# A change to a kernel

A Trainium2 kernel in raw Bass. Each change is traced through the code before it is run; then its result is given, and at the end why.

## The inputs

From the reference program:

~~~python
kernel_name = 'mk_xattn_seq_d2_seqx_r4_0f86f0'
~~~

The reference program's inputs, by name, type and shape:

~~~text
x: float32 [4, 512, 512]
ctx_2048: float32 [4, 64, 512]
mask_BxS2_bf1: bool [4, 64]
mask_BxS2_ik0: int32 [4, 64]
L0_xattn_ln1_w: float32 [512]
L0_xattn_ln1_b: float32 [512]
L0_xattn_q_w: float32 [512, 512]
L0_xattn_q_b: float32 [512]
L0_xattn_k_w: float32 [512, 512]
L0_xattn_k_b: float32 [512]
L0_xattn_v_w: float32 [512, 512]
L0_xattn_v_b: float32 [512]
L0_xattn_cproj_w: float32 [512, 512]
L0_xattn_cproj_b: float32 [512]
L0_xattn_ln2_w: float32 [512]
L0_xattn_ln2_b: float32 [512]
L0_xattn_fc_w: float32 [512, 2048]
L0_xattn_fc_b: float32 [2048]
L0_xattn_proj_w: float32 [2048, 512]
L0_xattn_proj_b: float32 [512]
L1_xattn_q_w: float32 [512, 512]
L1_xattn_q_b: float32 [512]
L1_xattn_kv_w: float32 [512, 1024]
L1_xattn_kv_b: float32 [1024]
L1_xattn_out_w: float32 [512, 512]
L1_xattn_out_b: float32 [512]
L1_xattn_postnorm_w: float32 [512]
L1_xattn_mlp_w1: float32 [512, 2048]
L1_xattn_mlp_b1: float32 [2048]
L1_xattn_mlp_w2: float32 [2048, 512]
L1_xattn_mlp_b2: float32 [512]
~~~

## The kernel

This version passes the check below. Parts that the changes do not touch are left out, as marked.

~~~python
from contextlib import ExitStack
import concourse.bass as bass
from concourse import mybir
F32 = mybir.dt.float32
F32R = mybir.dt.float32r
U8 = mybir.dt.uint8
I32 = mybir.dt.int32
ACT = mybir.ActivationFunctionType
ALU = mybir.AluOpType
AX_X = mybir.AxisListType.X
ds = bass.ds
P = 128
B, S, D = 4, 512, 512
C = 64
H, HD = 16, 32
INNER = 4 * D
KT = D // P
TT = S // P
HG = P // HD
G = H // HG
NK = S + C
ROWMASK, ROWMAX = 3 * HD, 3 * HD + 1
# ... lines 23 to 29 left out
PAIRS = HG // 2
ONE = 1
# ... lines 32 to 35 left out
        self.before = mlp_units
NU_MLP = 2 * KT * NGRP
LAYERS = [Layer(0, 0, 0), Layer(1, NU_MLP, 6 * KT)]
STEPS = [(j, t) for j in range(HG) for t in range(TT + 1)]
# ... lines 40 to 74 stand in the diff
FIRST0 = ["C", "T0", "K0", "T1", "K1", "T2", "T3", "Q0", "Q1"]
def results0(first, last):
    p = (lambda *ts: []) if first else (lambda *ts: [f"pO{t}" for t in ts])
# ... lines 78 to 88 left out
def use0(u, kind=None):
# ... lines 90 to 92 left out
def split_by_act(names):
    return [u for u in names if u.lstrip("n")[0] not in "RBO"]
USES, SPLITS = len(BODIES1[False]), len(split_by_act(ORDERS1[False]))
def use1(u, last=False, first=False):
    return FIRST.index(u) if first else len(FIRST) + BODIES1[last].index(u)
def split1(u, last=False, first=False):
    return split_by_act(FIRST).index(u) if first else \
        len(split_by_act(FIRST)) + split_by_act(ORDERS1[last]).index(u)
# ... lines 101 to 114 left out
def at(base, b, per, n):
    return b * per + (base + max(n, 0) + ONE)
def program(nc, x, ctx, mask_bool, mask_int, w, x1, xm, x2, q_parts, k_parts, x_turned, out):
    es = ExitStack()
    with es:
# ... lines 120 to 122 left out
        def sem(name):
            started.append(es.enter_context(nc.semaphore(name)))
            return started[-1]
        bank = [es.enter_context(nc.psum_tensor(f"bank{i}", [P, 512], F32)) for i in range(8)]
        W = sb("W", [P, 4, 2, KT, D], F32R)
        raw = sb("raw", [P, 2, D], F32)
        ident = sb("ident", [P, P], F32)
# ... lines 130 to 136 left out
        rows_ = sb("rows_", [P, 2 * B * C], F32R)
        NR_ATT = (2 * KT * S + 2 * KT * C + 2 * HG * S + 2 * HG * NK + 5 * H * VW
# ... lines 139 to 144 left out
        def cut(arena, sizes):
            o, parts = 0, []
            for n in sizes:
                parts.append(arena[:, o:o + n])
# ... lines 149 to 155 stand in the diff
        pick_last = rows_[3 * HD:3 * HD + HG * TT, :].bitcast(F32)
        xT_, cT_, QS_, KS_, VP_, ph_, pl_ = cut(RA, [
            2 * KT * S, 2 * KT * C, 2 * HG * S, 2 * HG * NK, 5 * H * VW, PRING * S, PRING * S])
        xT = xT_.rearrange("p (h k n) -> p h k n", h=2, k=KT)
        cT = cT_.rearrange("p (h k n) -> p h k n", h=2, k=KT)
        QS = QS_.rearrange("p (s j n) -> p s j n", s=2, j=HG)
        KS = KS_.rearrange("p (s j n) -> p s j n", s=2, j=HG)
        VP = VP_.rearrange("p (t h n) -> p t h n", t=5, h=H)
# ... lines 164 to 174 left out
        tokT = tok_.rearrange("p (k n) -> p k n", k=KT)
# ... lines 176 to 178 left out
        nm_main, nm_ctx, nm = nm_[:, 0:16], nm_[:, 16:32], nm_[:, 32:48]
# ... lines 180 to 223 left out
        pb_full = sem("pb_full")
        pb_free = sem("pb_free")
        act_out = sem("act_out")
# ... lines 227 to 233 stand in the diff
        s_full = sem("s_full")
        p_exp = sem("p_exp")
        p_hi = sem("p_hi")
# ... lines 237 to 253 left out
        x_split = sem("x_split")
# ... lines 255 to 330 left out
        def wait_apart(eng, *waits):
            for sem_, v in waits:
                eng.wait_ge(sem_, v)
            eng.sem_inc(passed, 1)
        block = es.enter_context(nc.Block())
        @block.sync
        def _(sp):
# ... lines 338 to 369 left out
            def attention0():
                src, dst = tokens(x), tokens(x1)
                def residual(b, t):
                    sp.dma_start(res0[:, t:t + 1, :], src[:, ds(b, 1), t:t + 1, :]).then_inc(res_loaded, 16)
                def store(b, t):
                    sp.dma_start(dst[:, ds(b, 1), t:t + 1, :], res0[:, t:t + 1, :]).then_inc(stored, 16)
# ... lines 376 to 399 left out
            def inputs1(nb):
                if not (isinstance(nb, int) and nb == 0):
                    sp.dma_start(tokT, x_turned[ds(nb, 1), :, :, :].rearrange("o p k n -> p (o k) n")).then_inc(x_loaded, 16)
                sp.dma_start(ctok, ctx[ds(nb, 1), :, :].rearrange("o c d -> (o c) d")).then_inc(c_loaded, 16)
            def attention1():
                src, dst = tokens(xm), tokens(x2)
# ... lines 406 to 409 left out
                def stack(nb, c, half, xs=(0, 1)):
                    to = stacked[c % 2][half]
                    heads = slice(2 * half, 2 * half + 2)
                    for x in xs:
                        dst_, src_, order_ = ((QS, q_parts, (0, 0, 1)), (KS, k_parts, (0, 1, 0)))[x]
                        wait_apart(sp, (parted[x][c % 2], at(0, nb, 32, 16 * (c // 2 + 1))))
                        rows_of = src_[c % 2].rearrange("(j p) h n -> p j h n", p=HD)
                        for r, part in enumerate(order_):
                            sp.dma_start(dst_[r * HD:(r + 1) * HD, c % 2, heads, :].bitcast(F32),
                                         rows_of[:, heads, part, :]).then_inc(to, 16)
                    if c < 2 and 1 in xs:
# ... lines 421 to 429 stand in the diff
                    def sums(h):
                        sp.wait_ge(sg_ready, at(0, b, H, h + 1))
                        row = sg[2 * HD:2 * HD + 1, h % 2, :]
                        if h < EARLY:
                            sp.dma_start(s_early[h:h + 1, :], row).then_inc(o_moved[h % 2], 16)
                        else:
                            sp.dma_start(s_last[(h - EARLY) * TT:(h - EARLY + 1) * TT, :],
                                         row.rearrange("o (t n) -> o t n", t=TT)).then_inc(o_moved[h % 2], 16)
# ... lines 438 to 442 left out
                    for c in range(G):
                        nc_ = (c + 2) % G
                        nb = b if c < 2 else b + 1
                        ahead = c < 2 or not last
                        pre = "" if c < 2 else "n"
# ... lines 448 to 455 stand in the diff
                        if c:
                            sums(HG * c - 1)
# ... lines 458 to 476 stand in the diff
                        if ahead:
                            pair(1)
                    sums(H - 1)
                    if last:
                        wait_apart(sp, (p_lo, at(0, b, BSTEP - LO_POOL, BSTEP - LO_POOL)),
# ... lines 482 to 484 left out
                    for t in range(TT):
                        wait_apart(sp, (pb_free, at(0, b, USES, use1(f"O{t}", last) + 1)))
                        sp.dma_start(dst[:, ds(b, 1), t:t + 1, :], tok[:, t:t + 1, :]).then_inc(stored1, 16)
# ... lines 488 to 491 left out
                for c in range(2):
                    sp.wait_ge(pb_free, use1(f"nQ{c}", first=True) + 1 + ONE)
# ... lines 494 to 497 left out
                    sp.wait_ge(pb_free, use1(f"nKC{c}", first=True) + 1 + ONE)
# ... lines 499 to 501 left out
                    if c == 0:
                        for k in range(KT):
# ... lines 504 to 510 stand in the diff
                batch(B - 1, True)
            def first_inputs1():
# ... lines 513 to 518 left out
            def constant_rows1():
                sp.wait_ge(f_full, NGRP * NCH * B + ONE)
                for slot in range(2):
                    for rows_of, n, src in ((QS[ROWMASK:ROWMASK + 1, slot, :, :], S, ones),
                                            (KS[ROWMASK:ROWMASK + 1, slot, :, 0:S], S, zeros),
                                            (KS[ROWMAX:ROWMAX + 1, slot, :, 0:S], S, ones),
# ... lines 525 to 527 left out
            def mlp(L):
# ... lines 529 to 535 left out
                dst = tokens((xm, out)[L.index])
# ... lines 537 to 578 left out
        def _(pool):
            pool.sem_inc(ident_ready, ONE)
            pool.memset(ident[:], 0.0).then_inc(ident_ready, 1)
# ... lines 582 to 594 left out
            pool.wait_ge(zeroed, 4 + HG + ONE)
# ... lines 596 to 619 left out
            def attention_weights(L):
# ... lines 621 to 626 left out
                for i in range(2):
                    first = before + KT + i * 2 * KT
                    def put_kv(u):
# ... lines 630 to 632 left out
                        pair = raw[:, u % 2, :].rearrange("p (n two) -> p two n", two=2)
# ... lines 634 to 640 left out
            def mlp_group_weights(L, g):
# ... lines 642 to 647 left out
                elif g == 0:
                    pool.wait_ge(pb_full, at(0, B - 1, USES, use1("KC3", True) + 1))
                elif g == 1 and L.index == 0:
                    pool.wait_ge(pb0_full, since(B - 1, USES0, use0("O3", REAR) + 1))
                elif g == 1:
                    pool.wait_ge(pb_full, at(0, B - 1, USES, use1("O3", True) + 1))
# ... lines 654 to 665 left out
            def attention0():
# ... lines 667 to 713 left out
                for _ in more:
                    pass
            def attention1():
                def batch(b, last):
                    more = mlp_group_weights(LAYERS[1], 0) if last else None
                    for n in range(BSTEP):
                        m, r = C if STEPS[n % NSTEP][1] == TT else P, n % PRING
                        if lo_by_pool(n):
                            wait_apart(pool, (p_exp, at(0, b, BSTEP, n + 1)))
                            pool.tensor_tensor(pl[0:m, r, :], pf[0:m, r, :], ph[0:m, r, :].bitcast(F32),
                                               ALU.subtract).then_inc(p_lo_pool, 1)
                        elif not hi_by_act(n):
# ... lines 726 to 731 stand in the diff
                        if t >= 0 and at_t == 2:
                            wait_apart(pool, (xres_loaded, at(0, b, 16, 16)))
                            pool.tensor_tensor(tok[:, t, :], tok[:, t, :], brow[:, :], ALU.add).then_inc(xres_biased, 1)
                    if last:
                        for _ in more:
# ... lines 737 to 741 left out
            def weights_lo(i):
                for k in range(KT):
                    pool.wait_ge(w0_hi, KT * (1, 3)[i] + k + 1 + ONE)
                    pool.tensor_tensor(W[:, (0, 3)[i], 1, k, :], first_w[2 + i][:, k, :],
                                       W[:, (0, 3)[i], 0, k, :].bitcast(F32), ALU.subtract).then_inc(w0_qo, 1)
# ... lines 747 to 753 left out
        def _(act):
# ... lines 755 to 772 left out
            def attention0():
# ... lines 774 to 781 left out
                def turned(nb, b, k, kind=None):
# ... lines 783 to 786 left out
                    act.activation(xT0[:, 0, k, :], src[:, :], ACT.Copy).then_inc(in_hi, 1)
                def context(b, kind=None):
                    src = full(b, "C" if kind is None else "nC", kind)
                    act.activation(cT0[:, 0, :, :], src[:, :].rearrange("p (k n) -> p k n", k=KT),
                                   ACT.Copy).then_inc(in_hi, 1)
                def keys_hi(nb, b, kind=None):
# ... lines 793 to 795 left out
                    act.activation(kk[:, 0, :], kf, ACT.Copy).then_inc(kh_ready, 1)
# ... lines 797 to 807 left out
                def q_hi(b, u, kind, of):
                    c = int(u[-1])
                    src = full(b, u, kind)
                    act.wait_ge(s0_full, since(of, 2 * G, 2 * c - 2))
# ... lines 812 to 818 left out
                def p_hi_(b, c):
                    act.wait_ge(o0_full, since(b, G, c - 1))
                    for a in range(PAIRS):
                        act.wait_ge(pt_full, since(b, 2 * G, 2 * c + a + 1))
                        act.activation(PT[:, c % 2, a, 0, :], bank[4 + a][:, :], ACT.Copy).then_inc(pt_hi, 1)
# ... lines 824 to 872 left out
                def weights_hi(i):
                    act.wait_ge(w0_loaded[i], 16 + ONE)
                    for k in range(KT):
                        act.activation(W[:, (1, 2, 0, 3)[i], 0, k, :], first_w[i][:, k, :], ACT.Copy).then_inc(w0_hi, 1)
# ... lines 877 to 896 left out
            def x_out(nb, k):
                act.wait_ge(x_full, KT * nb + k + 1 + ONE)
                src = bank[3 if nb < B - 1 else 2 + k % 2][:, :]
                if nb == 0:
                    act.activation(xT[:, 0, k, :], src, ACT.Copy).then_inc(x_hi, 1)
                else:
# ... lines 903 to 908 left out
                    act.activation(x_stage[nb][k], src, ACT.Copy).then_inc(x_moved, 1)
            def attention1():
                def full(b, u, last, first):
                    n = use1(u, last, first)
                    act.wait_ge(pb_full, at(0, b, USES, n + 1))
                    return bank[n % 2]
                def hi(b, u, last=False, first=False):
                    kind = u.lstrip("n")
                    if kind[0] in "QK":
                        c = int(kind[-1])
                        own = b + 1 if u[0] == "n" and not first else b
                        if not (first and c == 0):
                            wait_apart(act, (parted["QK".index(kind[0])][(c + 1) % 2],
                                             at(0, own, 32, 16 * ((c - 1) // 2 + 1) if c else 0)))
                    if kind[0] == "T":
                        k = int(kind[1:])
                        if k == 0:
                            wait_apart(act, (x_loaded, at(0, b, 16, 16)))
                        act.activation(xT[:, 0, k, :], tokT[:, k, :], ACT.Copy).then_inc(act_out, 1)
                        return
                    src = full(b, u, last, first)
                    if kind == "C":
                        dst, src = cT[:, 0, :, :], src[:, 0:KT * C].rearrange("p (k n) -> p k n", k=KT)
                    elif kind[0] == "V":
                        t = int(kind[1:])
                        if not first:
                            wait_apart(act, (pv_step, at(0, b, BSTEP, BSTEP - TT + t)))
                        m = C if t == TT else P
                        dst, src = VP[0:m, t, :, 0:HD], src[0:m, :].rearrange("p (h d) -> p h d", h=H)
                    elif kind[0] == "Q":
                        act.activation(qt[:, 0, :], src[:, :], ACT.Identity, bias=par("q_b1", int(kind[1:])))\
                            .then_inc(act_out, 1)
                        return
                    else:
                        o, n = (S, C) if kind[1] == "C" else (0, S)
                        act.activation(kt[:, 0, o:o + n], src[:, 0:n], ACT.Identity, bias=par("k_b1", int(kind[-1])))\
# ... lines 945 to 950 stand in the diff
                        before = n - PRING
                        waits = [(s_full, at(0, b, BSTEP, n + 1))]
                        if before < 0:
                            waits += [(p_lo, at(0, b, BSTEP - LO_POOL, 0)), (p_lo_pool, at(0, b, LO_POOL, 0))]
                        elif lo_by_pool(before):
                            waits += [(p_lo_pool, at(0, b, LO_POOL, lo_count(before)))]
                        else:
                            waits += [(p_lo, at(0, b, BSTEP - LO_POOL, lo_count(before)))]
                        if hi_by_act(n):
                            waits += [(pv_step, at(0, b, BSTEP, n - PRING + 1))]
# ... lines 961 to 965 left out
                    def o_out(h):
                        wait_apart(act, (pv_step, at(0, b, BSTEP, (h + 1) * (TT + 1))),
                                   (o_moved[h % 2], at(0, b, 128, 16 * (h // 2))), (o_free, at(0, b, H, h - 1)))
                        act.activation(sg[0:2 * HD + 1, h % 2, :], bank[6 + h % 2][0:2 * HD + 1, :], ACT.Copy)\
# ... lines 970 to 977 stand in the diff
                            h, t = divmod(n - LAG - 1, TT + 1)
                            if t == TT and h >= 0:
                                o_out(h)
                            if last and c == G - 1 and i == OPEN_NORM + 3:
                                sqrt_mlp(LAYERS[1], 0)
                            if i == NSTEP - 1 and NSTEP in at_step:
                                hi(b, at_step[NSTEP], last)
                    def as_hi_(k):
                        if k == 0:
                            wait_apart(act, (pv_step, at(0, b, BSTEP, BSTEP)))
                        wait_apart(act, (pb_free, at(0, b, USES, use1(f"B{k}", last) + 1)))
                        act.activation(AS[0][:, :, k, :], oa[:, k, :].rearrange("p (t n) -> p t n", t=TT),
                                       ACT.Identity, bias=par("v_b1", k)).then_inc(as_hi, 1)
                    if not last:
# ... lines 992 to 995 left out
                        hi(b, "nV2")
                        as_hi_(1)
                        hi(b, "nV3")
                        as_hi_(2)
                        hi(b, "nV4")
                        as_hi_(3)
                    else:
                        o_out(H - 1)
# ... lines 1004 to 1006 left out
                            turned_mlp(LAYERS[1], 0, u, 2 + u % 2)
                        as_hi_(KT - 1)
# ... lines 1009 to 1018 stand in the diff
                    batch(b, False)
                batch(B - 1, True)
# ... lines 1021 to 1062 left out
        def _(dve):
# ... lines 1064 to 1110 left out
            def norm_apply(L, q):
# ... lines 1112 to 1114 left out
                for t in range(HALF):
                    i = HALF * (q % 2) + t
                    dst, src = halves[q][:, t, :], raws[L.index][q][:, t, :]
# ... lines 1118 to 1127 left out
            def split_lo(dst, src, hi, sem_):
                dve.tensor_tensor(dst, src, hi.bitcast(F32), ALU.subtract).then_inc(sem_, 1)
# ... lines 1130 to 1154 left out
            def attention0():
                def turned(nb, k, u, kind=None):
# ... lines 1157 to 1184 left out
                def q_lo(of, u, kind=None):
                    c = int(u[-1])
                    dve.wait_ge(q_hi_ready, at(0, of, G, c + 1))
                    dve.scalar_tensor_tensor(out=qg[:, c % 2, 1, :], in0=bank[use0(u, kind) % 2][:, :],
                                             scalar=par("q_b", c), in1=qg[:, c % 2, 0, :].bitcast(F32),
                                             op0=ALU.add, op1=ALU.subtract).then_inc(pb0_free, 1)
                def less_max(b, c):
                    for u in (2 * c, 2 * c + 1):
# ... lines 1193 to 1197 left out
                        dve.tensor_tensor(ex[:, u % 2, :].rearrange("p (m n) -> p m n", m=8), s_,
                                          mx[:, u % 2, :].unsqueeze(2).to_broadcast([P, 8, C]),
                                          ALU.subtract).then_inc(s0_less, 1)
# ... lines 1201 to 1211 left out
                def o_lo_(b, c, ago=0):
                    dve.wait_ge(o0_hi, since(b, G, c + 1 - G * ago))
                    dve.scalar_tensor_tensor(out=aT[:, 1, c, :], in0=bank[6 + c % 2][:, :],
                                             scalar=par("v_b", c), in1=aT[:, 0, c, :].bitcast(F32),
                                             op0=ALU.add, op1=ALU.subtract).then_inc(o0_lo, 1)
# ... lines 1217 to 1292 left out
                dve.wait_ge(zeroed, 5 + HG + ONE)
                dve.tensor_copy(KM_[0:1, :].rearrange("p (b j n) -> p b j n", b=B, j=HG),
                                kbias[0:1, 0, :].bitcast(F32).rearrange("p (b n) -> p b n", b=B)
                                .unsqueeze(2).to_broadcast([1, B, HG, C])).then_inc(consts, 1)
# ... lines 1297 to 1301 left out
                turned(0, 2, "T2")
                turned(0, 3, "T3")
# ... lines 1304 to 1312 left out
            def x_lo(k):
                dve.wait_ge(x_hi, k + 1 + ONE)
                split_lo(xT[:, 1, k, :], bank[3][:, :], xT[:, 0, k, :], x_moved)
# ... lines 1316 to 1326 stand in the diff
                                 cT[:, 0, :, :], pb_free)
                    elif kind[0] == "V":
                        t = int(kind[1:])
                        m = C if t == TT else P
                        split_lo(VP[0:m, t, :, HD:2 * HD], src[0:m, :].rearrange("p (h d) -> p h d", h=H),
                                 VP[0:m, t, :, 0:HD], pb_free)
                    elif kind[0] == "Q":
                        dve.scalar_tensor_tensor(out=qt[:, 1, :], in0=src[:, :], scalar=par("q_b1", int(kind[1:])),
                                                 in1=qt[:, 0, :].bitcast(F32), op0=ALU.add,
                                                 op1=ALU.subtract).then_inc(pb_free, 1)
                    else:
                        o, n = (S, C) if kind[1] == "C" else (0, S)
                        dve.scalar_tensor_tensor(out=kt[:, 1, o:o + n], in0=src[:, 0:n], scalar=par("k_b1", int(kind[-1])),
                                                 in1=kt[:, 0, o:o + n].bitcast(F32), op0=ALU.add,
                                                 op1=ALU.subtract).then_inc(pb_free, 1)
                def max_step(nb, c, i):
                    j, t = STEPS[i]
                    dve.wait_ge(mm_full, at(0, nb, BSTEP, NSTEP * c + i + 1))
                    if t < TT:
                        dve.tensor_reduce(nm_main[:, TT * j + t:TT * j + t + 1], bank[2 + i % 2][:, :], AX_X, ALU.max,
                                          negate=True).then_inc(mm_free, 1)
                    else:
# ... lines 1349 to 1362 stand in the diff
                            return
                        m, r = C if STEPS[n % NSTEP][1] == TT else P, n % PRING
                        if hi_by_act(n):
                            dve.wait_ge(p_exp, at(0, b, BSTEP, n + 1))
                        else:
                            dve.wait_ge(p_hi, at(0, b, HI_POOL, hi_count(n)))
                        split_lo(pl[0:m, r, :], pf[0:m, r, :], ph[0:m, r, :], p_lo)
                    def o_sum(h):
                        j = h % HG
                        dve.wait_ge(sg_ready, at(0, b, H, h + 1))
                        dve.tensor_tensor(oa[HD * j:HD * j + HD, h // HG, :], bank[6 + h % 2][HD:2 * HD, :],
                                          sg[0:HD, h % 2, :], ALU.add).then_inc(o_free, 1)
                    def inverse(q):
# ... lines 1376 to 1378 left out
                        part = s_early[:, q * P:(q + 1) * P]
                        dve.reciprocal(part, part).then_inc(r_ready, 1)
# ... lines 1381 to 1384 left out
                    def scaled(k):
                        n = use1(f"B{k}", last)
                        if k == KT - 1:
                            dve.wait_ge(o_free, at(0, b, H, H))
                        dve.wait_ge(pb_full, at(0, b, USES, n + 1))
                        dve.tensor_tensor(oa[:, k, :], bank[n % 2][:, :], oa[:, k, :], ALU.mult).then_inc(pb_free, 1)
                    def as_lo_(k):
                        dve.wait_ge(as_hi, at(0, b, KT, k + 1))
                        dve.scalar_tensor_tensor(
                            out=AS[1][:, :, k, :], in0=oa[:, k, :].rearrange("p (t n) -> p t n", t=TT),
                            scalar=par("v_b1", k), in1=AS[0][:, :, k, :].bitcast(F32),
# ... lines 1396 to 1415 stand in the diff
                            if last and c == G - 1:
                                if i == OPEN_NORM:
                                    norm_stats(LAYERS[1], 0)
# ... lines 1419 to 1426 left out
                        for i in (NSTEP, NSTEP + 1):
                            if i in at_step:
                                lo(b, at_step[i], last)
# ... lines 1430 to 1460 left out
                    for t in range(TT):
                        n = use1(f"O{t}", last)
                        dve.wait_ge(pb_full, at(0, b, USES, n + 1))
                        dve.wait_ge(xres_biased, at(0, b, TT, t + 1))
                        dve.tensor_tensor(tok[:, t, :], bank[n % 2][:, :], tok[:, t, :], ALU.add).then_inc(pb_free, 1)
                for u in FIRST[:FIRST.index("nV0")]:
# ... lines 1467 to 1482 stand in the diff
                batch(B - 1, True)
            def mlp(L):
                def batch(b, g, ahead):
                    n0_ = base(L, NGRP * NCH) + g * B * NCH
                    def gelu(i):
# ... lines 1488 to 1492 left out
                        split_lo(gs[:, 1, i, :], gf[:, i % 2, :], gs[:, 0, i, :], g_lo)
# ... lines 1494 to 1546 left out
        def _(pe):
            HL = ((0, 0), (0, 1), (1, 0))
# ... lines 1549 to 1560 left out
            def attention0():
# ... lines 1562 to 1565 left out
                def turn_tokens(nb, b, k, u, kind=None):
                    if k == 0:
                        wait_apart(pe, (tok_normed, at(0, nb, 3, 3)))
                    dst = free(b, u, kind)
# ... lines 1570 to 1572 left out
                def context(nb, b, u, kind=None):
                    wait_apart(pe, (ctx_loaded, at(0, nb, 32, 32)))
                    dst = free(b, u, kind)
# ... lines 1576 to 1578 left out
                def keys(b, i, pre, kind=None):
                    if i == 0:
                        wait_apart(pe, (pb0_free, since(b, USES0, use0(f"{pre}C", kind) + 1)))
                    dst = free(b, f"{pre}K{i}", kind)
# ... lines 1583 to 1590 left out
                def values(b, kind):
                    dst = free(b, "V", kind)
# ... lines 1593 to 1598 left out
                def q_proj(b, u, kind=None):
# ... lines 1600 to 1603 left out
                    dst = free(b, u, kind)
# ... lines 1605 to 1610 left out
                def scores(b, c, q_done):
# ... lines 1612 to 1614 left out
                    for u in (2 * c, 2 * c + 1):
                        pe.wait_ge(s0_less, since(b, 2 * G, u - 1))
                        for i in range(2):
                            dst = bank[2 + u % 2][:, i * HG * C:(i + 1) * HG * C]
# ... lines 1619 to 1625 left out
                def turn(b, c):
# ... lines 1627 to 1645 left out
                def project(b, t, u, kind, ago):
                    if t == 0:
                        wait_apart(pe, (o0_lo, since(b, G, G - G * ago)))
                    dst = free(b, u, kind)
# ... lines 1650 to 1708 left out
                pe.transpose(bank[7][:, 0:NPAR], par_rows, ident[0:NPAR, 0:NPAR]).then_inc(par_turned, 1)
# ... lines 1710 to 1736 left out
            def attention1():
                U = LAYERS[1].before
                def free(b, u, last, first):
                    n = use1(u, last, first)
                    pe.wait_ge(pb_free, at(0, b, USES, n - 1))
                    return bank[n % 2]
                def project(b, u, part, parts, last=False, first=False):
# ... lines 1744 to 1746 left out
                    dst = free(b, u, last, first) if part == 0 else bank[n % 2]
# ... lines 1748 to 1751 left out
                    else:
                        if first:
                            pe.wait_ge(pb_free, use1("nC", first=True) + 1 + ONE)
                            pe.wait_ge(w_lo, U + {"Q": KT, "K": 3 * KT, "V": 5 * KT}[kind[0]] + ONE)
                        elif kind == "Q0":
                            wait_apart(pe, (pb_free, at(0, b, USES, use1("nC", last) + 1)), (x_split, at(0, b, KT, KT)))
                        mine = [(k, a, d) for k in range(KT) for a, d in HL]
                        mine = mine[len(mine) * part // parts:len(mine) * (part + 1) // parts]
                        for k, a, d in mine:
# ... lines 1761 to 1766 left out
                            else:
                                c = int(kind[-1])
                                src, m = (cT, C) if kind[:2] == "KC" else (xT, S)
                                op = pe.matmul(dst[:, 0:m], W[:, "QK".index(kind[0]), a, k, c * P:(c + 1) * P],
                                               src[:, d, k, :], start=start, stop=stop)
                    if part == parts - 1:
                        op.then_inc(pb_full, 1)
                def max_step(nb, c, i):
                    j, t = STEPS[i]
                    if t == 0 and j % 2 == 0:
                        wait_apart(pe, (stacked[c % 2][j // 2], at(0, nb, STACK, stack_count(c))))
                    pe.wait_ge(mm_free, at(0, nb, BSTEP, NSTEP * c + i - 1))
                    if t < TT:
                        pe.matmul(bank[2 + i % 2][:, :], QS[0:ROWMAX, c % 2, j, t * P:(t + 1) * P],
                                  KS[0:ROWMAX, c % 2, j, 0:S], start=True, stop=True).then_inc(mm_full, 1)
                    else:
                        for q in range(TT):
# ... lines 1784 to 1799 stand in the diff
                                  QS[0:ROWMAX + 1, c % 2, j, :], start=True, stop=True).then_inc(s_full, 1)
                    def values(n):
                        j, t = STEPS[n % NSTEP]
                        h = HG * (n // NSTEP) + j
                        m = C if t == TT else P
                        if t == 0:
                            wait_apart(pe, (o_free, at(0, b, H, h - 1)))
                        if lo_by_pool(n):
                            pe.wait_ge(p_lo_pool, at(0, b, LO_POOL, lo_count(n)))
                        else:
                            pe.wait_ge(p_lo, at(0, b, BSTEP - LO_POOL, lo_count(n)))
# ... lines 1811 to 1814 left out
                    def output(t, ks):
                        dst = free(b, f"O{t}", last, False)
# ... lines 1817 to 1823 left out
                        if KT - 1 in ks:
                            op.then_inc(pb_full, 1)
                    def spread_inverse(k):
                        dst = free(b, f"B{k}", last, False)
                        if k in (0, KT - 1):
                            wait_apart(pe, (r_ready, at(0, b, TT + 1, TT + (k == KT - 1))))
                        if k < KT - 1:
                            op = pe.matmul(dst[:, :], pick[:, k * P:(k + 1) * P], s_early, start=True, stop=True)
                        else:
                            for q in range(TT):
                                op = pe.matmul(dst[:, q * P:(q + 1) * P], pick_last[:, q * P:(q + 1) * P], s_last,
                                               start=True, stop=True)
                        op.then_inc(pb_full, 1)
# ... lines 1837 to 1858 stand in the diff
                    values(BSTEP - 3)
                    if not last:
                        project(b, "nV1", 0, 1)
                    values(BSTEP - 2)
                    values(BSTEP - 1)
# ... lines 1864 to 1872 left out
                    else:
                        wait_apart(pe, (mm_free, at(0, b, BSTEP, BSTEP)))
# ... lines 1875 to 1884 left out
                for u in FIRST[:FIRST.index("nV0")]:
                    for k in FIRST_X.get(u, ()):
                        x_turn(B - 1, k)
                    project(0, u, 0, 1, first=True)
# ... lines 1889 to 1899 stand in the diff
                    batch(b, False)
                batch(B - 1, True)
            def mlp(L):
# ... lines 1903 to 1961 left out
                else:
                    pe.wait_ge(pb_free, at(0, B - 1, USES, use1("O3", True) + 1))
# ... lines 1964 to 1987 left out
def kernel(**inputs):
# ... lines 1989 to 2003 left out
    parts = [nc.dram_tensor(n, (2, P, 2, m), F32, kind="Internal").ap() for n, m in (("q_parts", S), ("k_parts", NK))]
# ... lines 2005 to 2008 left out
~~~

## The check

Each version is built for the chip and then run in the instruction-level simulator with its race detector on. The run must end, and the outputs must be finite and agree with the reference within bounds. A version can fail by a data race, a semaphore race, a deadlock, NaN or inf, wrong values, a read of memory that it has not written, or a refusal by the build. The simulator fills memory that was never written with NaN and refuses most reads of bytes that still belong to an earlier tile.

## Change 1, to the kernel above

~~~diff
--- before.py
+++ after.py
@@ -40,35 +40,52 @@
 NSTEP = len(STEPS)
 BSTEP = G * NSTEP
 SCALE0, SCALE1 = HD ** -0.5, 1.0 / HD
-TURN = 17
+TURN = 15
+SHIFT = 5
 OPEN_NORM = 4
 EARLY = H - HG
 LAG = 4
-def max_items(i):
-    return range(max(i - 2, 0) * 10 // 7, min(max(i - 1, 0) * 10 // 7, NSTEP)) if i < 16 else range(0)
+def max_items(c, i, last):
+    if last and c == G - 1:
+        return []
+    if i < SHIFT:
+        return [(c, NSTEP - SHIFT + i)]
+    if last and c == G - 2:
+        return [(c + 1, 2 * (i - SHIFT) + m) for m in range(2)] if i < TURN else []
+    return [(c + 1, i - SHIFT)]
+def max_turns(c, last):
+    if last and c == G - 1:
+        return {}
+    if last and c == G - 2:
+        return {SHIFT: (c, 1), (SHIFT + TURN) // 2: (c + 1, 0), TURN: (c + 1, 1)}
+    return {SHIFT: (c, 1), TURN: (c + 1, 0)}
+def turn_name(c, pair):
+    return f"R{c}{pair}" if c < G else "nR00"
 def fillers(c, last):
     if c < 2:
         names = (f"Q{c + 2}", f"K{c + 2}", f"KC{c + 2}")
     else:
         names = () if last else (f"nQ{c - 2}", f"nK{c - 2}", f"nKC{c - 2}")
     turns = c == 1 and not last
-    spans = ((1, 5), (6, 5), (11, 1)) if turns else ((1, 6), (7, 5), (12, 1))
+    spans = ((0, 4), (6, 3), (9, 1)) if turns else ((0, 4), (6, 6), (12, 2))
     plan = [(s0, n, u) for (s0, n), u in zip(spans, names)]
     if turns:
-        plan += [(s0, 1, f"nT{k}") for k, s0 in enumerate((12, 13, 14, 15))] + [(16, 1, "nC")]
+        plan += [(s0, 1, f"nT{k}") for k, s0 in enumerate((10, 12, 14, 16))] + [(17, 1, "nC")]
     return plan
 def results(last):
     out = []
     for c in range(G):
-        turn = [(TURN + 0.5, 1, f"R{c + 1}")] if c + 1 < G else [] if last else [(TURN + 0.5, 1, "nR0")]
+        turn = [(i + 0.5, 1, turn_name(*of)) for i, of in max_turns(c, last).items()]
         out += [u for _, _, u in sorted(fillers(c, last) + turn)]
     out += [f"B{k}" for k in range(KT)] if last else ["nV0", "nV1", "B0", "nV2", "B1", "nV3", "B2", "nV4", "B3"]
     return out + [f"O{t}" for t in range(TT)]
 FIRST = (["nC", "nQ0", "nK0", "nKC0", "nQ1", "nK1", "nKC1"]
-         + [f"nV{t}" for t in range(TT)] + ["nR0", f"nV{TT}"])
+         + [f"nV{t}" for t in range(TT - 1)] + ["nR00"] + [f"nV{t}" for t in range(TT - 1, TT + 1)])
 def first_max(t, part):
     at = 2 * t + part
-    return range((5 * at + 1) // 2, (5 * (at + 1) + 1) // 2)
+    if t == TT - 1:
+        return range(10 + 3 * part, min(13 + 3 * part, NSTEP - SHIFT))
+    return range((10 * at + 5) // 6, (10 * at + 15) // 6)
 ORDERS1 = {False: results(False), True: results(True)}
 BODIES1 = {last: [u for u in us if u[:2] != "nT"] for last, us in ORDERS1.items()}
 FIRST_X = {"nKC0": (0, 1), "nK1": (2, 3)}
@@ -149,7 +166,7 @@
                 o += n
             return parts
         kbias = rows_[32:33, :].rearrange("p (l n) -> p l n", l=2)
-        nT = rows_[0:H, 0:2 * P].rearrange("p (s n) -> p s n", s=2)
+        nT = rows_[0:H // 2, :].rearrange("p (s a n) -> p s a n", s=2, a=2)
         zeros = rows_[H:H + 1, :].bitcast(F32)
         ones = rows_[33:34, :].bitcast(F32)
         pick = rows_[C:C + EARLY, :].bitcast(F32)
@@ -227,7 +244,7 @@
         act_own = sem("act_own")
         parted = [[sem(f"{x}_parted{i}") for i in range(2)] for x in "qk"]
         stacked = [[sem(f"stacked{i}_{j}") for j in range(2)] for i in range(2)]
-        maxed = [sem("maxed0"), sem("maxed1")]
+        maxed = [[sem(f"maxed{i}_{a}") for a in range(2)] for i in range(2)]
         mm_full = sem("mm_full")
         mm_free = sem("mm_free")
         nm_ready = sem("nm_ready")
@@ -421,9 +438,10 @@
                         sp.dma_start(KS[ROWMASK:ROWMASK + 1, c % 2, heads, S:NK].bitcast(F32),
                                      kbias[0:1, 1, ds(nb * C, C)].bitcast(F32).unsqueeze(1).to_broadcast([1, 2, C]))\
                             .then_inc(to, 16)
-                def max_row(nb, c):
-                    sp.dma_start(QS[ROWMAX:ROWMAX + 1, c % 2, :, :].rearrange("o j (q n) -> o (j q) n", n=P).bitcast(F32),
-                                 nT[:, c % 2, :].bitcast(F32)).then_inc(maxed[c % 2], 16)
+                def max_row(c, pair):
+                    sp.dma_start(QS[ROWMAX:ROWMAX + 1, c % 2, 2 * pair:2 * pair + 2, :]
+                                 .rearrange("o j (q n) -> o (j q) n", n=P).bitcast(F32),
+                                 nT[:, c % 2, pair, :].bitcast(F32)).then_inc(maxed[c % 2][pair], 16)
                 def residual(b):
                     sp.dma_start(tok, src[:, ds(b, 1), :, :]).then_inc(xres_loaded, 16)
                 def batch(b, last):
@@ -448,8 +466,13 @@
                         def pair(half, xs=(0, 1)):
                             wait_apart(sp, (s_full, at(0, b, BSTEP, NSTEP * c + 2 * (TT + 1) * (half + 1))))
                             stack(nb, nc_, half, xs)
+                        turned = max_turns(c, last)
+                        def turned_row(i):
+                            of, pair = turned[i]
+                            wait_apart(sp, (pb_free, at(0, b, USES, use1(turn_name(of, pair), last) + 1)))
+                            max_row(of % G, pair)
                         if last and c == G - 1:
-                            wait_apart(sp, (pb_full, at(0, b, USES, use1(f"R{G - 1}", last) + 1)),
+                            wait_apart(sp, (pb_full, at(0, b, USES, use1(f"R{G - 1}1", last) + 1)),
                                        (parted[0][1], at(0, b, 32, 32)), (parted[1][1], at(0, b, 32, 32)))
                             for q in range(2):
                                 tokens_ahead(LAYERS[1], q)
@@ -458,19 +481,22 @@
                         if c == 2 and not last:
                             wait_apart(sp, (x_split, at(0, b, KT, KT)))
                             residual(b)
+                        if SHIFT in turned:
+                            turned_row(SHIFT)
                         if ahead:
                             wait_apart(sp, (pb_free, at(0, b, USES, use1(f"{pre}Q{nc_}", last) + 1)))
                             parts(0, nb, nc_)
                         sums(HG * c)
+                        if (SHIFT + TURN) // 2 in turned:
+                            turned_row((SHIFT + TURN) // 2)
                         if ahead:
                             pair(0, (0,))
+                        sums(HG * c + 1)
+                        if ahead:
                             wait_apart(sp, (pb_free, at(0, b, USES, use1(f"{pre}KC{nc_}", last) + 1)))
                             parts(1, nb, nc_)
-                        sums(HG * c + 1)
-                        if not (last and c == G - 1):
-                            u = f"R{c + 1}" if c + 1 < G else "nR0"
-                            wait_apart(sp, (pb_free, at(0, b, USES, use1(u, last) + 1)))
-                            max_row(b if c + 1 < G else b + 1, (c + 1) % G)
+                        if TURN in turned:
+                            turned_row(TURN)
                         if ahead:
                             pair(0, (1,))
                         sums(HG * c + 2)
@@ -504,7 +530,7 @@
                             x_store(B - 1, k)
                 for i in range(2):
                     sp.wait_ge(x_stored[i], 16 * (B - 1) * KT // 2 + ONE)
-                sp.wait_ge(pb_free, use1("nR0", first=True) + 1 + ONE)
+                sp.wait_ge(pb_free, use1("nR00", first=True) + 1 + ONE)
                 max_row(0, 0)
                 with sp.Fori(0, B - 1) as b:
                     batch(b, False)
@@ -726,6 +752,13 @@
                             wait_apart(pool, (p_exp, at(0, b, BSTEP, n + 1)), (pv_step, at(0, b, BSTEP, n - PRING + 1)))
                             pool.tensor_scalar(ph[0:m, r, :], pf[0:m, r, :], 1.0, 0.0,
                                                ALU.mult, ALU.add).then_inc(p_hi, 1)
+                        if not last and n // NSTEP == 1:
+                            for s0, _, u in fillers(1, last):
+                                if u[:2] == "nT" and n % NSTEP == s0 + 2:
+                                    k = int(u[2:])
+                                    wait_apart(pool, (act_out, at(0, b, SPLITS, split1(u, last) + 1)))
+                                    pool.tensor_tensor(xT[:, 1, k, :], tokT[:, k, :], xT[:, 0, k, :].bitcast(F32),
+                                                       ALU.subtract).then_inc(x_split, 1)
                         if last and n >= 2 * NSTEP and n % 5 == 0:
                             next(more, None)
                         t, at_t = divmod(n - 3 * NSTEP, TT + 1)
@@ -945,6 +978,11 @@
                             .then_inc(act_out, 1)
                         return
                     act.activation(dst, src, ACT.Copy).then_inc(act_out, 1)
+                def max_turned(b, u, nb, c, pair, last=False, first=False):
+                    n = use1(u, last, first)
+                    wait_apart(act, (pb_full, at(0, b, USES, n + 1)), (pb_free, at(0, b, USES, n)),
+                               (maxed[c % 2][pair], at(0, nb, 32, 16 * (c // 2))))
+                    act.activation(nT[:, c % 2, pair, :], bank[n % 2][0:H // 2, 0:P], ACT.Copy).then_inc(pb_free, 1)
                 def batch(b, last):
                     def exp(n):
                         m, r = C if STEPS[n % NSTEP][1] == TT else P, n % PRING
@@ -970,8 +1008,12 @@
                             .then_inc(sg_ready, 1)
                     for c in range(G):
                         at_step = {s0 + n: u for s0, n, u in fillers(c, last)}
+                        turns = max_turns(c, last)
                         for i in range(NSTEP):
                             n = NSTEP * c + i
+                            if i - 1 in turns:
+                                of, pair = turns[i - 1]
+                                max_turned(b, turn_name(of, pair), b + of // G, of % G, pair, last)
                             exp(n)
                             if i in at_step:
                                 hi(b, at_step[i], last)
@@ -1009,10 +1051,13 @@
                         for u in range(2, 4):
                             turned_mlp(LAYERS[1], 0, u, 2 + u % 2)
                 act.activation(cols[:, NPAR + 3:NPAR + 4], cols[:, NPAR:NPAR + 1], ACT.Exp)
-                for u in split_by_act(FIRST):
+                for u in FIRST:
                     for k in FIRST_X.get(u, ()):
                         x_out(B - 1, k)
-                    hi(0, u, first=True)
+                    if u == "nR00":
+                        max_turned(0, u, 0, 0, 0, first=True)
+                    else:
+                        hi(0, u, first=True)
                 for i in range(2):
                     act.wait_ge(x_stored[i], 16 * (B - 1) * KT // 2 + ONE)
                 with act.Fori(0, B - 1) as b:
@@ -1316,11 +1361,9 @@
             def attention1():
                 def lo(b, u, last=False, first=False):
                     kind = u.lstrip("n")
+                    if kind[0] == "T":
+                        return
                     dve.wait_ge(act_out, at(0, b, SPLITS, split1(u, last, first) + 1))
-                    if kind[0] == "T":
-                        k = int(kind[1:])
-                        split_lo(xT[:, 1, k, :], tokT[:, k, :], xT[:, 0, k, :], x_split)
-                        return
                     src = bank[use1(u, last, first) % 2]
                     if kind == "C":
                         split_lo(cT[:, 1, :, :], src[:, 0:KT * C].rearrange("p (k n) -> p k n", k=KT),
@@ -1349,14 +1392,10 @@
                         dve.tensor_reduce(nm_ctx[:, TT * j:TT * j + TT],
                                           bank[2 + i % 2][:, 0:TT * C].rearrange("p (q n) -> p q n", q=TT),
                                           AX_X, ALU.max, negate=True).then_inc(mm_free, 1)
-                def max_join(nb, c):
-                    dve.wait_ge(mm_free, at(0, nb, BSTEP, NSTEP * (c + 1)))
-                    dve.tensor_tensor(nm, nm_main, nm_ctx, ALU.min).then_inc(nm_ready, 1)
-                def max_turned(b, u, nb, c, last=False, first=False):
-                    n = use1(u, last, first)
-                    dve.wait_ge(pb_full, at(0, b, USES, n + 1))
-                    dve.wait_ge(maxed[c % 2], at(0, nb, 32, 16 * (c // 2)))
-                    dve.tensor_copy(nT[:, c % 2, :], bank[n % 2][0:H, 0:P]).then_inc(pb_free, 1)
+                def max_join(nb, c, pair):
+                    dve.wait_ge(mm_free, at(0, nb, BSTEP, NSTEP * c + NSTEP // 2 * (pair + 1)))
+                    mine = slice(H // 2 * pair, H // 2 * (pair + 1))
+                    dve.tensor_tensor(nm[:, mine], nm_main[:, mine], nm_ctx[:, mine], ALU.min).then_inc(nm_ready, 1)
                 def batch(b, last):
                     def lo_p(n):
                         if n < 0 or lo_by_pool(n):
@@ -1396,20 +1435,17 @@
                             op0=ALU.add, op1=ALU.subtract).then_inc(as_lo, 1)
                     for c in range(G):
                         at_step = {s0 + n + 1: u for s0, n, u in fillers(c, last)}
-                        ahead = not (last and c == G - 1)
-                        nb, nc_ = (b, c + 1) if c + 1 < G else (b + 1, 0)
+                        turns = max_turns(c, last)
                         for i in range(NSTEP):
                             n = NSTEP * c + i
-                            if ahead:
-                                for m in max_items(i):
-                                    max_step(nb, nc_, m)
-                                if i == TURN - 1:
-                                    max_join(nb, nc_)
+                            for of, m in max_items(c, i, last):
+                                max_step(b + of // G, of % G, m)
+                            if i + 1 in turns:
+                                of, pair = turns[i + 1]
+                                max_join(b + of // G, of % G, pair)
                             lo_p(n - 1)
                             if i in at_step:
                                 lo(b, at_step[i], last)
-                            if ahead and i == TURN:
-                                max_turned(b, f"R{nc_}" if c + 1 < G else "nR0", nb, nc_, last)
                             h, t = divmod(n - LAG - 2, TT + 1)
                             if t == TT and h >= 0:
                                 o_sum(h)
@@ -1467,16 +1503,19 @@
                     lo(0, u, first=True)
                     if u == "nKC0":
                         dve.memset(VP[:, :, :, 2 * HD:VW].bitcast(F32), 1.0).then_inc(consts, 1)
-                for t in range(TT):
+                for t in range(TT - 1):
                     for i in first_max(t, 0):
                         max_step(0, 0, i)
                     if t:
                         lo(0, f"nV{t - 1}", first=True)
                     for i in first_max(t, 1):
                         max_step(0, 0, i)
-                max_join(0, 0)
+                max_join(0, 0, 0)
+                lo(0, f"nV{TT - 2}", first=True)
+                for part in range(2):
+                    for i in first_max(TT - 1, part):
+                        max_step(0, 0, i)
                 lo(0, f"nV{TT - 1}", first=True)
-                max_turned(0, "nR0", 0, 0, first=True)
                 lo(0, f"nV{TT}", first=True)
                 with dve.Fori(0, B - 1) as b:
                     batch(b, False)
@@ -1784,16 +1823,17 @@
                             op = pe.matmul(bank[2 + i % 2][:, q * C:(q + 1) * C], QS[0:ROWMAX, c % 2, j, q * P:(q + 1) * P],
                                            KS[0:ROWMAX, c % 2, j, S:NK], start=True, stop=True)
                         op.then_inc(mm_full, 1)
-                def max_turn(b, u, nb, c, last=False, first=False):
+                def max_turn(b, u, nb, c, pair, last=False, first=False):
                     dst = free(b, u, last, first)
-                    wait_apart(pe, (nm_ready, at(0, nb, G, c + 1)))
-                    pe.transpose(dst[0:H, 0:P], nm, ident[:, :]).then_inc(pb_full, 1)
+                    wait_apart(pe, (nm_ready, at(0, nb, 2 * G, 2 * c + pair + 1)))
+                    pe.transpose(dst[0:H // 2, 0:P], nm[:, H // 2 * pair:H // 2 * (pair + 1)], ident[:, :])\
+                        .then_inc(pb_full, 1)
                 def batch(b, last):
                     def scores(n):
                         c, i = divmod(n, NSTEP)
                         j, t = STEPS[i]
-                        if i == 0:
-                            wait_apart(pe, (maxed[c % 2], at(0, b, 32, 16 * (c // 2 + 1))))
+                        if t == 0 and j % 2 == 0:
+                            wait_apart(pe, (maxed[c % 2][j // 2], at(0, b, 32, 16 * (c // 2 + 1))))
                         pe.wait_ge(p_exp, at(0, b, BSTEP, n - 1))
                         m = C if t == TT else P
                         pe.matmul(bank[4 + n % 2][0:m, :], KS[0:ROWMAX + 1, c % 2, j, t * P:t * P + m],
@@ -1837,22 +1877,21 @@
                     for c in range(G):
                         at_step = {s0 + part: (u, part, n) for s0, n, u in fillers(c, last) for part in range(n)
                                    if u[:2] != "nT"}
-                        ahead = not (last and c == G - 1)
-                        nb, nc_ = (b, c + 1) if c + 1 < G else (b + 1, 0)
+                        turns = max_turns(c, last)
                         for i in range(NSTEP):
                             scores(NSTEP * c + i)
-                            if ahead:
-                                for m in max_items(i):
-                                    max_step(nb, nc_, m)
+                            for of, m in max_items(c, i, last):
+                                max_step(b + of // G, of % G, m)
                             if NSTEP * c + i >= LAG:
                                 values(NSTEP * c + i - LAG)
                             if i in at_step:
                                 u, part, n = at_step[i]
                                 project(b, u, part, n, last)
-                            if not ahead and i >= 17:
+                            if last and c == G - 1 and i >= 17:
                                 spread_inverse(i - 17)
-                            if ahead and i == TURN:
-                                max_turn(b, f"R{nc_}" if c + 1 < G else "nR0", nb, nc_, last)
+                            if i in turns:
+                                of, pair = turns[i]
+                                max_turn(b, turn_name(of, pair), b + of // G, of % G, pair, last)
                     values(BSTEP - 4)
                     if not last:
                         project(b, "nV0", 0, 1)
@@ -1889,11 +1928,12 @@
                 pe.wait_ge(consts, 5 + ONE)
                 pe.wait_ge(x_moved, KT * B + ONE)
                 for t in range(TT):
+                    if t == TT - 1:
+                        max_turn(0, "nR00", 0, 0, 0, first=True)
                     for part in range(2):
                         for i in first_max(t, part):
                             max_step(0, 0, i)
                         project(0, f"nV{t}", part, 2, first=True)
-                max_turn(0, "nR0", 0, 0, first=True)
                 project(0, f"nV{TT}", 0, 1, first=True)
                 pe.wait_ge(w_lo, U + 6 * KT + ONE)
                 with pe.Fori(0, B - 1) as b:
~~~

### Trace

1. Inventory, in diff order.
- Constants: TURN 15, SHIFT 5; `max_items`, `max_turns`, `turn_name`, new filler spans, use order, FIRST, `first_max`.
- `nT` becomes 8 rows × 512 of `rows_`; `maxed` becomes 2×2 semaphores.
- SP: `max_row` per pair, three `turned_row` places, sums/parts reordered, "R31", "nR00".
- Pool: takes the `xT[:,1]` splits and `x_split`.
- ACT: takes `max_turned`, which writes `nT` and increments pb_free.
- DVE: loses both of those; `max_join` per pair.
- PE: `max_turn` per pair; `scores` waits at i=0 and i=10.

2. Item schedule (NSTEP=20, BSTEP=80). For ordinary c, steps 0..4 give items 15..19 of c and steps 5..19 give items 0..14 of c+1. In the last batch with c=2, steps 5..14 give two items each, 0..19 of c=3; c=3 issues none. The preloop `first_max` gives 0-1, 2-3, 4, 5-6, 7-8, 9, then 10-12 and 13-14. Each item is issued once, in ascending order, identically on PE and DVE, so the mm_full, mm_free and bank 2/3 parity counts hold.

3. Are the columns of a pair complete at its join? Pair 0 is items 0..9, nm columns 0..7. Its join is at i=14, where item 9 has just been done, and it waits mm_free 20c+10. Pair 1 joins at i=4 after item 19, waiting 20c+20. Last c=2: join (3,0) at i=9 follows item 9, and (3,1) at i=14 follows item 19. nm_ready runs 1 (preloop), then 2 for (0,1), eight per batch; PE waits `2 * c + pair + 1` over 2G. These match.

4. Removing `max_turned` from DVE removes its pb_full wait, which kept the next join from overwriting nm under the transpose. Does anything else order it? Join (c+1,0) at step 14 follows DVE's mm_full wait for item 9, a matmul that PE issues after transpose (c,0). The Trainium skill's tensor-engine page says matmuls start and complete in program order, so the transpose has read nm. Pair 1 is alike: join (3,1) follows item 19, long after turn (2,1) at step 5. Closed.

5. Use order. Plain c: Q in steps 0..3, turn at 5, K 6..11, KC 12..13, turn at 15. c=1 non-last: Q 0..3, turn 5, K 6..8, KC 9, turn 15, nC 17. No turn falls inside a filler span, so pb_full order equals the sorted order. USES = 4·5+1+9+4 = 34, even, so consecutive uses across batches alternate banks 0/1; FIRST has 13 entries and batches start at 13. PE issues nR00 before nV3, as FIRST lists it.

6. pb_free now has two incrementing engines: can an increment from the wrong one satisfy a wait? ACT waits `(pb_free, at(0, b, USES, n))` first, so all earlier uses are freed. The next DVE increment is normally in `lo`, which waits an act_out that ACT raises after its turn; the skill's PSUM page gives ScalarE strict FIFO. Successors: R01→K, R10→Q3, R20→nC, nR00→nV0 (or nV3 in the preloop), all through act_out. In the last batch R21, R30 and R31 are all ACT's, and B0 follows; DVE has waited sg_ready in `o_sum` for heads of c=3 first, raised by ACT much later than R31. The increments are totally ordered.

7. `nT` bytes: 2·2·128 = 512 columns, the width 2·4·64 of `rows_`; rows 0..7 are disjoint from rows 16, 32, 33 and 64 up. What else the left-out lines keep in rows 0..7 is not printed. ACT waits `maxed[c % 2][pair]` at 16·(c//2) before overwriting, so the prior DMA has read. The DMA merges j stride 512 with q stride 128 into 8 rows, matching nm column TT·j+t. The transpose [128,8]→[8,128] and the ACT copy from PSUM partitions 0..7 are legal.

8. maxed counts: [0][0] gets one increment in the preloop, then c=1 in each batch and c=3 in each batch but the last; batch b, c=0 needs 32b+16, present. [0][1] gets c=0 and c=2 in the batch. Scores wait at j=0 and j=2. Row 97 of QS that pair (c,·) overwrites was read by scores of c-2, earlier in PE order than the transpose SP's pb_free wait rests on.

9. Does the Pool split race? Pool at c=1, n%20 = 12, 14, 16, 18 waits act_out of nT0..3, which ACT raises at 11, 13, 15, 17. ACT saw pb_full of K3 at step 9, so PE has finished xT for batch b. tokT was loaded, as ACT waited x_loaded. SP's residual into `tok` waits x_split. Operands are SBUF only, the form Pool's `weights_lo` already uses. PE's nQ0 at c=2 waits x_split KT.

10. Deadlock trial. PE step 5 of c: turn needs DVE step 4. ACT step 6 needs that turn and Q's `lo` at DVE step 5, which needs PE item 0 of c+1, issued before the turn. ACT step 16 needs KC's `lo` at DVE step 15, which needs KC's `hi` at ACT step 14. No cycle. SP in c: sums(4c-1) at ACT step 4, row SHIFT at 6, sums(4c) at 9, Q stack, sums(4c+1) at 14, KC parts at 15, row TURN at 16. PE needs the SHIFT row at step 10 and the TURN row at the next c. In the last c=2 the middle row comes at 11, between sums at 9 and 14.

11. Preloop: join (0,0) follows item 9; PE's nR00 waits nV1 freed, done by DVE at t=2; ACT waits nV2's `lo`, which follows the join. DVE then takes items 10..14, which PE issues around nV3. SP's `max_row(0, 0)` now reads as c=0, pair 0, with pb_free of nR00 before it.

12. Stacks: item 10 of c+2 comes at step 15 of c+1, after SP's pair(1) of c at s_full 20c+20. Last c=2 reaches item 10 of c=3 at step 10, stacked during c=1. Overwrites of slot c%2 wait s_full of c, behind c's own max items on PE.

13. Weighing: every count and order traced closes. The riskiest new access is ACT's pb_free increment beside DVE's; the `(pb_free, at(0, b, USES, n))` wait and the following act_out wait close it. The remaining doubt is left-out users of `rows_`. The forecast is that the version passes.

Verdict before the run: it passes the check (chance of passing: 83 in 100).

### Result

The version passed the check. It also gave the right result on a Trainium2 chip.

## Why change 1 passed

A near version deadlocked:

~~~text
DeadlockException: Deadlock detected!
simulate(): machine quiescent with 14 timeline(s) still parked — deadlock:
  Core 0: PE waits for DVE, DVE waits for PE.
  The program has branches, so an instruction said to be still to come may never run.
  Core 0: PE is stuck at I-10562 (Matmult, kernel.py:1819): mm_free (Sem128) is 15 and must be >= 16. DVE I-6212 (TensorReduce, kernel.py:1389) would add 1, but DVE is stuck at it; 144 more instructions would add to it.
[cut]
~~~

From that version to this one:

~~~diff
--- before.py
+++ after.py
@@ -85,5 +85,5 @@
     at = 2 * t + part
     if t == TT - 1:
-        return range(10 + 2 * part, min(12 + 2 * part, NSTEP - SHIFT))
+        return range(10 + 3 * part, min(13 + 3 * part, NSTEP - SHIFT))
     return range((10 * at + 5) // 6, (10 * at + 15) // 6)
 ORDERS1 = {False: results(False), True: results(True)}
~~~

The easiest place to break was the tiling of the score-maximum items, now split between the preloop and the batches. The batches begin at item 15 (`NSTEP - SHIFT + i` with `i` = 0), so the preloop must issue exactly 0..14. Here `first_max` gives 0-1, 2-3, 4, 5-6, 7-8, 9, and its `range(10 + 3 * part, min(13 + 3 * part, NSTEP - SHIFT))` adds 10-12 and 13-14.

The near version's line adds only 10-11 and 12-13, so nobody issues item 14. PE and DVE share the function and agree on the order, but the absolute waits of `max_step` no longer fit.

At item 15 PE's wait is 14 plus `ONE`, which is met, so `mm_full` reaches 16. DVE's item 15 asks `NSTEP * c + i + 1`, 16 plus `ONE`, 17, and parks. PE's item 16 asks `mm_free` 15 plus `ONE`, 16, but 14 items give 15.

That is the message's "mm_free (Sem128) is 15 and must be >= 16", with DVE stuck at its TensorReduce. The rule comes from the code's counts; the message confirms PE's number. DVE's 17 is derived from the code, since the message does not print it.

The trace in hindsight. Step 2 decided it: it listed the preloop as ending "then 10-12 and 13-14" and required each item once, which is the count that the near version breaks.

Recounted: USES 34, FIRST 13, item 10 of the last c=2 at step 10, `sums` at ACT steps 4, 9 and 14.

Step 7 left open who else uses rows 0..7 of `rows_`, on left-out lines; the simulator pass shows no race or wrong value there, and the chip run gave the right result. Steps 4 to 6 and 9 to 12 argued orders that no near version tested one by one (not run).

To carry over. When a sequence of counted steps is split between a preloop and a loop, expand both ranges and check that they meet with no gap, because waits by absolute count deadlock on a skipped item even when producer and consumer skip it together.
